# A change to a kernel

A Trainium2 kernel in Tile. Each change is traced through the code before it is run; then its result is given, and at the end why.

## The inputs

The reference program's inputs, by name, type and shape:

~~~text
x: float32 [128, 128, 512]
adj: float32 [128, 128, 128]
L0_gnn_W: float32 [8, 512, 64]
L0_gnn_b: float32 [8, 64]
L0_gnn_a_self: float32 [8, 64]
L0_gnn_a_neigh: float32 [8, 64]
L1_gnn_W1: float32 [1024, 512]
L1_gnn_b1: float32 [1024]
L1_gnn_gamma: float32 [1024]
L1_gnn_beta: float32 [1024]
L1_gnn_W2: float32 [512, 1024]
L1_gnn_b2: float32 [512]
~~~

## The kernel

This version passes the check below. Lines that stand in the diff are not repeated here, as marked.

~~~python
from contextlib import ExitStack
import concourse.bass as bass
import concourse.tile as tile
from concourse import mybir
from concourse.masks import make_identity
from concourse._compat import with_exitstack
F32 = mybir.dt.float32
AF = mybir.ActivationFunctionType
ALU = mybir.AluOpType
AX = mybir.AxisListType
EPS = 1e-5
# ... lines 12 to 17 stand in the diff
    tc: tile.TileContext,
    x: bass.AP,
    adj: bass.AP,
    w0: bass.AP,
    b0: bass.AP,
    a_self: bass.AP,
    a_neigh: bass.AP,
    w1t: bass.AP,
    b1: bass.AP,
    gamma: bass.AP,
    beta: bass.AP,
    w2t: bass.AP,
    b2: bass.AP,
    out: bass.AP,
):
    nc = tc.nc
    G, N, F = x.shape
    P = 128
    DH = w1t.shape[1]
    H = 8
    U = F // H
# ... lines 39 to 65 stand in the diff
        return t
# ... lines 67 to 317 stand in the diff
):
    import numpy as np
    import concourse.bacc as bacc
    from concourse.bass_utils import run_bass_kernel_spmd
    w0 = np.asarray(L0_gnn_W)
    host = {
        "x": x,
        "adj": adj,
        "w0": w0.transpose(1, 0, 2).reshape(w0.shape[1], -1),
        "b0": np.asarray(L0_gnn_b).reshape(-1),
        "a_self": np.asarray(L0_gnn_a_self).reshape(-1),
        "a_neigh": np.asarray(L0_gnn_a_neigh).reshape(-1),
        "w1t": np.asarray(L1_gnn_W1).T,
        "b1": L1_gnn_b1,
        "gamma": L1_gnn_gamma,
        "beta": L1_gnn_beta,
        "w2t": np.asarray(L1_gnn_W2).T,
        "b2": L1_gnn_b2,
    }
    nc = bacc.Bacc("TRN2", target_bir_lowering=False, num_devices=1)
    arrays, args = {}, []
    for name, a in host.items():
        a = np.ascontiguousarray(a)
        arrays[f"in_{name}_dram"] = a
        args.append(
            nc.dram_tensor(
                f"in_{name}_dram", a.shape, mybir.dt.from_np(a.dtype), kind="ExternalInput"
            ).ap()
        )
    shape = tuple(np.shape(x))
    args.append(nc.dram_tensor("out_0_dram", shape, F32, kind="ExternalOutput").ap())
    with tile.TileContext(nc) as tc:
        kernel_body(tc, *args)
    r = run_bass_kernel_spmd(nc, [arrays], core_ids=[0])
    return r.results[0]["out_0_dram"]
~~~

## The check

Each version is built for the chip and then run in the instruction-level simulator with its race detector on. The run must end, and the outputs must be finite and agree with the reference within bounds. A version can fail by a data race, a semaphore race, a deadlock, NaN or inf, wrong values, a read of memory that it has not written, or a refusal by the build. The simulator fills memory that was never written with NaN and refuses most reads of bytes that still belong to an earlier tile. Tile gives a tile its slot at its first write; tiles of one tag take their slots in the order in which the code first writes them, while other ready work may be reordered; a deadlock over slots is found when the kernel is built. The race detector takes semaphore waits and drains, with what follows from them, as order. Queue order serves between TensorE's matmuls and transposes, except in the row-tile case below; on another engine it does not order a compute instruction's write after an earlier compute instruction's read, whatever the distance. It also counts as data races, when nothing orders them, two engines on one PSUM bank and 32-partition quadrant, reads included; two matmuls from different row tiles of one tiling mode into one bank and quadrant; and two Pool instructions in which different Q7 cores both read or both write the same 16 partitions, the cores being counted from each operand's start partition. A wait on an engine's compute instruction covers its earlier compute instructions. Most reads of SBUF or PSUM bytes last written under another tensor's name are refused, padding included.

## Change 1, to the kernel above

~~~diff
--- before.py
+++ after.py
@@ -12,6 +12,13 @@
 SLOPE = 0.2
 BIG = 1e10
 TINY = 1.1754944e-38
+def ACTV(nc, out, in_, func, **kw):
+    if func==AF.Prelu:
+        a=kw.pop('alpha')
+        nc.scalar.activation(out, in_, AF.Identity, **kw)
+        nc.vector.scalar_tensor_tensor(out, out, a, out, op0=ALU.mult, op1=ALU.max)
+    else:
+        nc.scalar.activation(out, in_, func, **kw)
 @with_exitstack
 def kernel_body(
     ctx: ExitStack,
@@ -39,27 +46,38 @@
     KF = F // P
     KH = DH // P
     HALF = 512
-    HH = HALF // N
-    assert N == P and F == HALF and DH == 2 * HALF and H == 2 * HH
-    SROW = 32
-    KE = SROW + H
+    QU = HALF // 2
+    HH = H // 2
+    assert N == P and F == HALF and DH == 2 * HALF and H * N == 2 * HALF and G % 2 == 0
+    PAIRS = G // 2
     const = ctx.enter_context(tc.tile_pool(name="const", bufs=1))
-    work = ctx.enter_context(tc.tile_pool(name="work", bufs=2))
+    work = ctx.enter_context(tc.tile_pool(name="work", bufs=1))
     small = ctx.enter_context(tc.tile_pool(name="small", bufs=4))
+    dram = ctx.enter_context(tc.tile_pool(name="dram", bufs=3, space=bass.MemoryType.DRAM))
     psum = ctx.enter_context(tc.tile_pool(name="psum", bufs=8, space=bass.MemoryType.PSUM))
     def bank(name):
         return psum.tile([P, HALF], F32, tag="bank", name=name)
     st = {}
-    def load(g):
-        s = st[g] = {}
-        s["x"] = work.tile([P, F], F32, tag="x", name=f"x_{g}", bufs=6)
-        s["a"] = work.tile([P, N], F32, tag="a", name=f"a_{g}", bufs=4)
-        nc.sync.dma_start(s["x"], x[g])
-        nc.sync.dma_start(s["a"], adj[g])
-    AHEAD = 3
+    def load(p):
+        s = st[p] = {}
+        gs = slice(2 * p, 2 * p + 2)
+        s["a"] = work.tile([P, 2, N], F32, tag="a", name=f"a_{p}", bufs=2)
+        nc.sync.dma_start(s["a"], adj[gs].rearrange("g n e -> n g e"))
+        s["w"] = work.tile([P, 2, N], F32, tag="w", name=f"w_{p}")
+        for g in range(2):
+            nc.sync.dma_start(s["w"][:, g, :], adj[2 * p + g, 0, :].partition_broadcast(P))
+        s["x"] = work.tile([P, 2, F], F32, tag="x", name=f"x_{p}", bufs=3)
+        nc.sync.dma_start(s["x"], x[gs].rearrange("g n f -> n g f"))
     load(0)
-    w0_sb = const.tile([P, KF, F], F32, name="w0_sb")
-    nc.sync.dma_start(w0_sb, w0.rearrange("(k p) c -> p k c", p=P))
+    def block(dst, ap, i, j, rows, cols):
+        nc.sync.dma_start(
+            dst, ap[i * rows:(i + 1) * rows, j * cols:(j + 1) * cols]
+            .rearrange("(k p) c -> p k c", p=P)
+        )
+    w0_sb = const.tile([P, 7, KF // 2, QU], F32, name="w0_sb")
+    w0_12 = work.tile([P, KF // 2, QU], F32, tag="y2", name="w0_12")
+    for dst, i, j in ((w0_sb[:, 0], 0, 0), (w0_12, 0, 1), (w0_sb[:, 1], 1, 0), (w0_sb[:, 2], 1, 1)):
+        block(dst, w0, i, j, F // 2, QU)
     def spread(ap, n, name):
         t = const.tile([P, n], F32, name=name)
         nc.scalar.dma_start(t, ap.partition_broadcast(P))
@@ -67,251 +85,530 @@
     an_bc = spread(a_neigh, F, "an_bc")
     as_bc = spread(a_self, F, "as_bc")
     b0_bc = spread(b0, F, "b0_bc")
-    load(1)
-    w1_sb = const.tile([P, KF, DH], F32, name="w1_sb")
-    nc.sync.dma_start(w1_sb, w1t.rearrange("(k p) c -> p k c", p=P))
-    b1_bc = spread(b1, DH, "b1_bc")
-    g_bc = spread(gamma, DH, "g_bc")
-    be_bc = spread(beta, DH, "be_bc")
     b2_bc = spread(b2, F, "b2_bc")
-    load(2)
-    w2_sb = const.tile([P, KH, F], F32, name="w2_sb")
-    nc.sync.dma_start(w2_sb, w2t.rearrange("(k p) c -> p k c", p=P))
+    bw_bc = const.tile([P, F], F32, name="bw_bc")
+    b1_sb = const.tile([P, KH], F32, name="b1_sb")
+    gb = const.tile([P, 2, KH], F32, name="gb")
+    for t, ap in ((b1_sb, b1), (gb[:, 0, :], gamma), (gb[:, 1, :], beta)):
+        nc.scalar.dma_start(t, ap.rearrange("(k p) -> p k", p=P))
+    w1_sb = const.tile([P, 7, KF // 2, HALF], F32, name="w1_sb")
+    staged = work.tile([P, 2, DH], F32, tag="h", name="staged")
+    w1_21 = staged[:, 0, :].rearrange("p (k c) -> p k c", k=KF // 2)
+    for dst, i, j in ((w1_sb[:, 0], 0, 0), (w1_21, 0, 1), (w1_sb[:, 1], 1, 0), (w1_sb[:, 2], 1, 1)):
+        block(dst, w1t, i, j, F // 2, HALF)
+    w2_sb = const.tile([P, 7, KH // 2, QU + 1], F32, name="w2_sb")
+    w2_12 = staged[:, 1, :].rearrange("p (k c) -> p k c", k=KH // 2)
+    w2_blocks = ((w2_sb[:, 0, :, :QU], 0, 0), (w2_12, 0, 1), (w2_sb[:, 1, :, :QU], 1, 0),
+                 (w2_sb[:, 2, :, :QU], 1, 1))
+    for dst, i, j in w2_blocks:
+        block(dst, w2t, i, j, DH // 2, QU)
     ident = const.tile([P, P], F32, name="ident")
     make_identity(nc, ident)
-    mhalf = const.tile([P, 1], F32, name="mhalf")
+    mhalf = const.tile([P, 2], F32, name="mhalf")
     nc.gpsimd.memset(mhalf, -0.5)
-    wa = const.tile([P, KF, KE], F32, name="wa")
-    nc.gpsimd.memset(wa, 0.0)
-    for a_bc, c0 in ((an_bc, 0), (as_bc, SROW)):
-        for k in range(KF):
-            prod = work.tile([P, H, U], F32, tag="prod", name=f"prod_{c0}_{k}")
-            nc.vector.tensor_mul(prod.rearrange("p h u -> p (h u)"), w0_sb[:, k, :], a_bc)
-            nc.vector.tensor_reduce(wa[:, k, c0:c0 + H], prod, AX.X, ALU.add)
-    lhs_aug, rhs_aug = [], []
-    for n in range(2):
-        l = const.tile([KE, N], F32, name=f"lhs_aug{n}")
-        nc.gpsimd.memset(l[0:SROW], 1.0)
-        r = const.tile([KE, H, N], F32, name=f"rhs_aug{n}")
-        nc.gpsimd.memset(r[0:SROW], 0.0)
-        nc.gpsimd.tensor_copy(
-            r[SROW:KE], ident[SROW:KE, SROW:KE].unsqueeze(2).to_broadcast([H, H, N])
-        )
-        lhs_aug.append(l)
-        rhs_aug.append(r)
-    def rstd_of(var, name):
-        ve = small.tile([P, 1], F32, tag="ve", name=f"ve_{name}")
-        nc.vector.tensor_scalar(ve, var, EPS, None, op0=ALU.add)
-        rs = small.tile([P, 1], F32, tag="rs", name=f"rs_{name}")
-        nc.gpsimd.tensor_tensor(rs, ve, mhalf, op=ALU.pow)
-        return rs
-    def moments(t, n, name):
-        q = n // HALF
-        stats = small.tile([P, q, 6], F32, tag=f"stats{q}", name=f"stats_{name}")
-        for i in range(q):
-            nc.vector.bn_stats(stats[:, i, :], t[:, i * HALF:(i + 1) * HALF])
-        mv = small.tile([P, 2], F32, tag="mv", name=f"mv_{name}")
-        nc.vector.bn_aggr(mv, stats.rearrange("p q s -> p (q s)"))
-        return mv
-    def s1_transpose(g):
-        s = st[g]
-        pt = bank(f"pt_{g}")
-        for k in range(KF):
-            nc.tensor.transpose(pt[:, k * P:(k + 1) * P], s["x"][:, k * P:(k + 1) * P], ident)
-        pa = bank(f"pa_{g}")
-        nc.tensor.transpose(pa[:, :N], s["a"], ident)
-        xT = s["xT"] = work.tile([P, KF, N], F32, tag="xT", name=f"xT_{g}")
-        nc.scalar.copy(xT.rearrange("p k n -> p (k n)"), pt)
-        hT = s["hT"] = work.tile([P, N], F32, tag="hT", name=f"hT_{g}")
-        deg = small.tile([P, 1], F32, tag="deg", name=f"deg_{g}")
+    mean1 = const.tile([P, 1], F32, name="mean1")
+    nc.gpsimd.memset(mean1, 1.0 / DH)
+    fts = []
+    for i in range(2):
+        t = const.tile([P, 2, H, U + 1], F32, name=f"ft{i}")
+        nc.gpsimd.memset(t[:, :, :, U:], 1.0)
+        fts.append(t)
+    def second_sums(eng, w, b12):
+        b11, b21, b22, t4, t1, t2, t3 = (w[i] for i in range(7))
+        eng.tensor_tensor(t1, b12, b11, op=ALU.subtract)
+        eng.tensor_tensor(t2, b22, t1, op=ALU.subtract)
+        eng.tensor_tensor(t3, b22, b12, op=ALU.subtract)
+        eng.tensor_tensor(t4, b21, t2, op=ALU.subtract)
+    def prepare_first():
+        second_sums(nc.vector, [w0_sb[:, i] for i in range(7)], w0_12)
+    def prepare_hidden():
+        a11, a12, a22, s1, s2, s3, s4 = (w1_sb[:, i] for i in range(7))
+        nc.gpsimd.tensor_tensor(s1, w1_21, a22, op=ALU.add)
+        nc.gpsimd.tensor_tensor(s2, s1, a11, op=ALU.subtract)
+        nc.gpsimd.tensor_tensor(s3, a11, w1_21, op=ALU.subtract)
+        nc.gpsimd.tensor_tensor(s4, a12, s2, op=ALU.subtract)
+    def prepare_output():
+        gbs = const.tile([P, KH, 2], F32, name="gbs")
+        nc.vector.tensor_scalar(gbs[:, :, 0], gb[:, 0, :], 1.0 / DH, None, op0=ALU.mult)
+        nc.vector.tensor_copy(gbs[:, :, 1], gb[:, 1, :])
+        pv = [bank(f"pv{j}") for j in range(2)]
+        for blk, i, j in w2_blocks:
+            for k in range(KH // 2):
+                nc.tensor.matmul(
+                    pv[j][:2, :QU], gbs[:, i * KH // 2 + k, :], blk[:, k, :],
+                    start=(i == 0 and k == 0), stop=(i == 1 and k == KH // 2 - 1),
+                )
+        sums = const.tile([2, F], F32, name="sums")
+        for j in range(2):
+            nc.vector.tensor_copy(sums[:, j * QU:(j + 1) * QU], pv[j][:2, :QU])
+        sums_d = dram.tile([2, F], F32, tag="sums_d", name="sums_d")
+        nc.scalar.dma_start(sums_d, sums)
+        gw = work.tile([P, F], F32, tag="y2", name="gw")
+        for c, t in ((0, gw), (1, bw_bc)):
+            nc.scalar.dma_start(t, sums_d[c].partition_broadcast(P))
+        for blk, i, j in w2_blocks:
+            for k in range(KH // 2):
+                c = i * KH // 2 + k
+                nc.vector.scalar_tensor_tensor(
+                    blk[:, k, :], blk[:, k, :], gb[:, 0, c:c + 1], gw[:, j * QU:(j + 1) * QU],
+                    op0=ALU.mult, op1=ALU.subtract,
+                )
+        second_sums(nc.vector, [w2_sb[:, i, :, :QU] for i in range(7)], w2_12)
+        for i in (0, 1, 5):
+            nc.vector.memset(w2_sb[:, i, :, QU:], 1.0 / DH)
+    steps = []
+    def step(lag, time):
+        def keep(fn):
+            steps.append((time, len(steps), lag, fn))
+            return fn
+        return keep
+    def at(lag, time, fn, *args):
+        step(lag, time)(lambda p, s: fn(p, s, *args))
+    def chain(kind, lag, times, side, multiply, widths):
+        w, w1 = widths
+        tag = f"chain{w1}"
+        def product(p, s, i):
+            where, start = {1: ("X", 1), 2: ("Y", 1), 6: ("X", 0), 5: ("W", 1), 7: ("X", 0),
+                            4: ("X", 0), 3: ("W", 0)}[i]
+            if start:
+                s[kind, where] = bank(f"{kind}{where}_{p}")
+            multiply(s, i, s[kind, where], start)
+        def copy(p, s, i):
+            n = w1 if i < 2 else w
+            t = s[kind, i] = work.tile([P, w1], F32, tag=f"{tag}_{i}", name=f"{kind}{i}_{p}")
+            nc.scalar.copy(t[:, :n], s[kind, "X"][:, :n])
+        for i, t in zip((1, 2, 6, 5, 7, 4, 3), times):
+            at(lag, t, product, i)
+        for i, t in enumerate(times[7:]):
+            at(lag, t, copy, i)
+    @step(0, 33.0)
+    def nodes(p, s):
+        a = s["a"]
+        dd = small.tile([P, 2], F32, tag="dd", name=f"dd_{p}")
+        junk = work.tile([P, N], F32, tag="junk", name=f"junk_{p}")
+        for g in range(2):
+            nc.vector.scalar_tensor_tensor(
+                junk, a[:, g, :], 0.0, s["w"][:, g, :], op0=ALU.not_equal, op1=ALU.mult,
+                accum_out=dd[:, g:g + 1],
+            )
+        dn = small.tile([P, 2], F32, tag="dn", name=f"dn_{p}")
+        nc.vector.tensor_scalar(dn, dd, TINY, None, op0=ALU.max)
+        nc.vector.reciprocal(dn, dn)
+        nc.vector.scalar_tensor_tensor(dn, dd, 0.0, dn, op0=ALU.is_gt, op1=ALU.mult)
+        s["hD"] = work.tile([P, 2, N], F32, tag="hD", name=f"hD_{p}")
+        for g in range(2):
+            nc.vector.tensor_scalar(
+                s["hD"][:, g, :], a[:, g, :], 0.0, dn[:, g:g + 1], op0=ALU.not_equal, op1=ALU.mult
+            )
+    @step(0, 36.0)
+    def mask(p, s):
+        s["neg"] = work.tile([P, 2, N], F32, tag="neg", name=f"neg_{p}", bufs=2)
+        nc.gpsimd.tensor_scalar(s["neg"], s["a"], -1.0, BIG, op0=ALU.add, op1=ALU.mult)
+    @step(1, 1.75)
+    def transposes(p, s):
+        s["pt"] = []
+        for g in range(2):
+            t = bank(f"pt_{p}_{g}")
+            for k in range(KF):
+                nc.tensor.transpose(
+                    t[:, k * P:(k + 1) * P], s["x"][:, g, k * P:(k + 1) * P], ident
+                )
+            s["pt"].append(t)
+        s["pa"] = bank(f"pa_{p}")
+        for i, t in enumerate((s["a"], s["hD"])):
+            for g in range(2):
+                c = (2 * i + g) * N
+                nc.tensor.transpose(s["pa"][:, c:c + N], t[:, g, :], ident)
+    def x_evict(p, s, g):
+        if g == 0:
+            s["xT"] = work.tile([P, 2, KF, N], F32, tag="xT", name=f"xT_{p}")
+        nc.scalar.copy(s["xT"][:, g].rearrange("p k n -> p (k n)"), s["pt"][g])
+    at(1, 2.6, x_evict, 0)
+    at(1, 3.2, x_evict, 1)
+    @step(1, 3.8)
+    def d_evict(p, s):
+        s["hDT"] = work.tile([P, 2, N], F32, tag="hDT", name=f"hDT_{p}")
+        nc.scalar.copy(s["hDT"].rearrange("p g n -> p (g n)"), s["pa"][:, 2 * N:])
+    @step(1, 3.3)
+    def edges(p, s):
+        deg = small.tile([P, 2], F32, tag="deg", name=f"deg_{p}")
+        hT = work.tile([P, 2, N], F32, tag="hT", name=f"hT_{p}")
+        for g in range(2):
+            nc.vector.tensor_scalar(
+                hT[:, g, :], s["pa"][:, g * N:(g + 1) * N], 0.0, None, op0=ALU.not_equal,
+                op1=ALU.add, accum_out=deg[:, g:g + 1],
+            )
+        nc.vector.tensor_scalar(deg, deg, 1.0, None, op0=ALU.max)
+        nc.vector.reciprocal(deg, deg)
+        s["hB"] = work.tile([P, 2, N], F32, tag="hB", name=f"hB_{p}")
+        for g in range(2):
+            nc.vector.tensor_scalar(
+                s["hB"][:, g, :], hT[:, g, :], deg[:, g:g + 1], None, op0=ALU.mult
+            )
+    @step(1, 24.94)
+    def propagator(p, s):
+        s["pd"] = bank(f"pd_{p}")
+        for g in range(2):
+            nc.tensor.matmul(
+                s["pd"][:, g * N:(g + 1) * N], s["hB"][:, g, :], s["hDT"][:, g, :],
+                start=True, stop=True,
+            )
+    @step(1, 25.8)
+    def r_evict(p, s):
+        s["R"] = work.tile([P, 2, N], F32, tag="R", name=f"R_{p}", bufs=3)
+        nc.scalar.copy(s["R"].rearrange("p g n -> p (g n)"), s["pd"][:, :2 * N])
+    def first_sums(s, key, name, a, i, engine, tag):
+        if i == 0:
+            shape = list(a[0][0].shape)
+            s[key] = work.tile([P, 4] + shape[1:], F32, tag=tag, name=name)
+        t = s[key]
+        in0, in1, op = (
+            (a[1][0], a[1][1], ALU.add), (t[:, 0], a[0][0], ALU.subtract),
+            (a[0][0], a[1][0], ALU.subtract), (a[0][1], t[:, 1], ALU.subtract),
+        )[i]
+        engine.tensor_tensor(t[:, i], in0, in1, op=op)
+    def halves(t, n):
+        return [[t[:, g, :n], t[:, g, n:]] for g in range(2)]
+    def x_sums(p, s, i):
+        first_sums(s, "xS", f"xS_{p}", halves(s["xT"], KF // 2), i, nc.gpsimd, "xS")
+    for i in range(4):
+        at(1, 10.4 + 0.65 * i, x_sums, i)
+    def rows_product(s, i, a, sums, w, n, nk, extra, to, start):
+        lhs = {1: a[0][0], 2: a[0][1], 3: sums[:, 3], 4: a[1][1], 5: sums[:, 0], 6: sums[:, 1],
+               7: sums[:, 2]}[i]
+        rhs = w[:, {1: 0, 2: 1, 3: 2, 4: 3, 5: 4, 6: 5, 7: 6}[i]]
+        n += extra if i in (1, 2, 6) else 0
+        for k in range(nk):
+            nc.tensor.matmul(
+                to[:, :n], lhs[:, k, :], rhs[:, k, :n], start=bool(start) and k == 0,
+                stop=(k == nk - 1), skip_group_check=True,
+            )
+    def feature(s, i, to, start):
+        rows_product(s, i, halves(s["xT"], KF // 2), s["xS"], w0_sb, QU, KF // 2, 0, to, start)
+    chain("pf", 1, (17.06, 17.94, 18.81, 19.69, 20.56, 23.19, 24.06, 18.0, 19.75, 21.55), 0,
+          feature, (QU, QU + 1))
+    def by_head(t):
+        return t[:, :QU].rearrange("p (h u) -> p h u", h=HH)
+    def f_sum(p, s, g, j, i, where):
+        ft = s["ft"] = fts[p % 2]
+        dst = ft[:, g, j * HH:(j + 1) * HH, :U]
+        if i is None:
+            nc.scalar.copy(dst, by_head(s["pf", where]))
+        else:
+            nc.vector.tensor_tensor(dst, by_head(s["pf", i]), by_head(s["pf", where]), op=ALU.add)
+    at(1, 18.95, f_sum, 0, 0, 0, "Y")
+    at(1, 22.1, f_sum, 1, 1, 2, "W")
+    at(1, 25.0, f_sum, 0, 1, 1, "W")
+    at(1, 25.4, f_sum, 1, 0, None, "X")
+    def product(p, s, g, c):
+        if (g, c) == (0, 0):
+            s["sc"] = small.tile([P, 2, 2, H], F32, tag="sc", name=f"sc_{p}")
+        t = s["prod", g, c] = work.tile([P, H, U], F32, tag="prod", name=f"prod_{p}_{g}{c}", bufs=2)
+        nc.gpsimd.tensor_tensor(
+            t, s["ft"][:, g, :, :U], (an_bc, as_bc)[c].rearrange("p (h u) -> p h u", h=H),
+            op=ALU.mult,
+        )
+    def score(p, s, g, c):
+        nc.vector.tensor_reduce(s["sc"][:, c, g, :], s["prod", g, c], AX.X, ALU.add)
+    at(1, 25.5, product, 0, 0)
+    at(1, 26.8, product, 1, 0)
+    at(1, 28.0, product, 0, 1)
+    at(1, 29.3, product, 1, 1)
+    at(1, 27.0, score, 0, 0)
+    at(1, 28.3, score, 1, 0)
+    at(1, 31.0, score, 0, 1)
+    at(1, 31.8, score, 1, 1)
+    @step(1, 32.35)
+    def transpose_scores(p, s):
+        s["pr"] = bank(f"pr_{p}")
+        nc.tensor.transpose(
+            s["pr"][:2 * H, :N], s["sc"][:, 0].rearrange("p g h -> p (g h)"), ident
+        )
+    @step(1, 32.6)
+    def spread_rows(p, s):
+        rows = work.tile([2 * H, N], F32, tag="rows", name=f"rows_{p}")
+        nc.vector.tensor_copy(rows, s["pr"][:2 * H, :N])
+        rd = dram.tile([2, H, N], F32, tag="rd", name=f"rd_{p}")
+        nc.sync.dma_start(rd.rearrange("g h n -> (g h) n"), rows)
+        s["nb"] = work.tile([P, 2, H, N], F32, tag="nb", name=f"nb_{p}")
+        for g in range(2):
+            nc.sync.dma_start(
+                s["nb"][:, g].rearrange("p h n -> p (h n)"),
+                rd[g].rearrange("h n -> (h n)").partition_broadcast(P),
+            )
+    def masked(p, s, g, q):
+        t = s["nb"][:, g, q * HH:(q + 1) * HH, :]
+        nc.gpsimd.tensor_tensor(
+            t, t, s["neg"][:, g, None, :].to_broadcast([P, HH, N]), op=ALU.add
+        )
+    def leaky(p, s, g, q):
+        for h in range(q * HH, (q + 1) * HH):
+            t = s["nb"][:, g, h, :]
+            ACTV(nc, t, t, AF.Prelu, bias=s["sc"][:, 1, g, h:h + 1], alpha=SLOPE)
+    def largest(p, s, g, q):
+        if (g, q) == (0, 0):
+            s["nm"] = small.tile([P, 2, H], F32, tag="nm", name=f"nm_{p}")
+        hs = slice(q * HH, (q + 1) * HH)
+        nc.vector.tensor_reduce(
+            s["nm"][:, g, hs], s["nb"][:, g, hs, :], AX.X, ALU.max, negate=True
+        )
+    def exponential(p, s, g, q):
+        for h in range(q * HH, (q + 1) * HH):
+            t = s["nb"][:, g, h, :]
+            ACTV(nc, t, t, AF.Exp, bias=s["nm"][:, g, h:h + 1])
+    for (g, q), tm, tl, tx, te in (
+        ((0, 0), 0.0, 3.9, 5.5, 12.5), ((0, 1), 1.3, 5.8, 7.6, 13.8),
+        ((1, 0), 3.9, 7.2, 10.5, 15.1), ((1, 1), 5.2, 9.2, 11.5, 16.4),
+    ):
+        at(2, tm, masked, g, q)
+        at(2, tl, leaky, g, q)
+        at(2, tx, largest, g, q)
+        at(2, te, exponential, g, q)
+    @step(2, 21.44)
+    def e_transpose(p, s):
+        for g in range(2):
+            for q in range(2):
+                t = s["pet", g, q] = bank(f"pet_{p}_{g}{q}")
+                for h in range(HH):
+                    nc.tensor.transpose(
+                        t[:, h * N:(h + 1) * N], s["nb"][:, g, q * HH + h, :], ident
+                    )
+    def e_evict(p, s, g, q):
+        if (g, q) == (0, 0):
+            s["eT"] = work.tile([P, 2, H, N], F32, tag="eT", name=f"eT_{p}")
+        copy = (nc.scalar.copy, nc.vector.tensor_copy)[q]
+        copy(
+            s["eT"][:, g, q * HH:(q + 1) * HH, :].rearrange("p h n -> p (h n)"), s["pet", g, q]
+        )
+    at(2, 22.3, e_evict, 0, 0)
+    at(2, 22.6, e_evict, 0, 1)
+    at(2, 23.3, e_evict, 1, 0)
+    at(2, 23.4, e_evict, 1, 1)
+    def attend(p, s, g):
+        for q in range(2):
+            t = s["pav", g, q] = bank(f"pav_{p}_{g}{q}")
+            for h in range(HH):
+                nc.tensor.matmul(
+                    t[:, h * (U + 1):(h + 1) * (U + 1)], s["eT"][:, g, q * HH + h, :],
+                    s["ft"][:, g, q * HH + h, :], start=True, stop=True,
+                )
+    at(2, 25.4, attend, 0)
+    at(2, 27.1, attend, 1)
+    def attended(p, s, g):
+        if g == 0:
+            s["y"] = work.tile([P, 2, F], F32, tag="y", name=f"y_{p}")
+        rden = small.tile([P, 2, HH], F32, tag="rden", name=f"rden_{p}_{g}")
+        for q in range(2):
+            t = s["pav", g, q][:, :HH * (U + 1)].rearrange("p (h u) -> p h u", h=HH)
+            nc.vector.reciprocal(rden[:, q, :], t[:, :, U])
+            nc.vector.tensor_tensor(
+                s["y"][:, g, q * QU:(q + 1) * QU].rearrange("p (h u) -> p h u", h=HH),
+                t[:, :, :U], rden[:, q, :].unsqueeze(2).to_broadcast([P, HH, U]), op=ALU.mult,
+            )
+    at(2, 27.7, attended, 0)
+    at(2, 29.1, attended, 1)
+    def add_bias(p, s, g):
+        nc.gpsimd.tensor_tensor(s["y"][:, g, :], s["y"][:, g, :], b0_bc, op=ALU.add)
+    at(2, 30.5, add_bias, 0)
+    at(2, 31.8, add_bias, 1)
+    def residual(p, s, g):
+        y = s["y"][:, g, :]
+        nc.vector.scalar_tensor_tensor(y, y, 0.0, s["x"][:, g, :], op0=ALU.max, op1=ALU.add)
+        moments(p, s, "a", y, g)
+    def moments(p, s, key, t, g):
+        if g == 0:
+            s["mv", key] = small.tile([P, 2, 2], F32, tag="mv", name=f"mv{key}_{p}")
+        stats = small.tile([P, 6], F32, tag="stats", name=f"stats{key}_{p}_{g}")
+        nc.vector.bn_stats(stats, t)
+        nc.vector.bn_aggr(s["mv", key][:, g, :], stats)
+        if g == 1:
+            ve = small.tile([P, 2], F32, tag="ve", name=f"ve{key}_{p}")
+            nc.vector.tensor_scalar(ve, s["mv", key][:, :, 1], EPS, None, op0=ALU.add)
+            s["rs", key] = small.tile([P, 2], F32, tag="rs", name=f"rs{key}_{p}")
+            nc.gpsimd.tensor_tensor(s["rs", key], ve, mhalf, op=ALU.pow)
+    def normalize(s, key, t, g):
         nc.vector.tensor_scalar(
-            hT, pa[:, :N], 0.0, None, op0=ALU.not_equal, op1=ALU.add, accum_out=deg
-        )
-        ew = s["ew"] = small.tile([P, 1], F32, tag="ew", name=f"ew_{g}")
-        nc.vector.tensor_copy(ew, pa[:, 0:1])
-        nc.vector.tensor_scalar(deg, deg, 1.0, None, op0=ALU.max)
-        be = small.tile([P, 1], F32, tag="be", name=f"be_{g}")
-        nc.vector.reciprocal(be, deg)
-        hb = s["hb"] = work.tile([P, N], F32, tag="hb", name=f"hb_{g}")
-        nc.scalar.activation(hb, hT, AF.Copy, scale=be)
-        neg = s["neg"] = work.tile([P, N], F32, tag="neg", name=f"neg_{g}")
-        nc.gpsimd.tensor_scalar(neg, s["a"], -1.0, BIG, op0=ALU.add, op1=ALU.mult)
-    def s2_features(g):
-        s = st[g]
-        l, r = lhs_aug[g % 2], rhs_aug[g % 2]
-        pe = bank(f"pe_{g}")
+            t, t, s["mv", key][:, g, 0:1], s["rs", key][:, g:g + 1], op0=ALU.subtract,
+            op1=ALU.mult,
+        )
+    at(2, 32.9, residual, 0)
+    at(2, 34.3, residual, 1)
+    @step(2, 37.0)
+    def first_output(p, s):
+        for g in range(2):
+            normalize(s, "a", s["y"][:, g, :], g)
+    def skip(p, s, g):
+        if g == 0:
+            s["o"] = work.tile([P, 2, F], F32, tag="o", name=f"o_{p}", bufs=2)
+        nc.vector.scalar_tensor_tensor(
+            s["o"][:, g, :], s["y"][:, g, :], 2.0, b2_bc, op0=ALU.mult, op1=ALU.add
+        )
+    at(3, 9.0, skip, 0)
+    at(3, 9.8, skip, 1)
+    def propagate(p, s, g):
+        t = s["pz", g] = bank(f"pz_{p}_{g}")
         for k in range(KF):
             nc.tensor.matmul(
-                pe[:KE, :N], wa[:, k, :], s["xT"][:, k, :], start=(k == 0), stop=(k == KF - 1)
-            )
-        nc.scalar.copy(l[SROW:KE], pe[SROW:KE, :N])
-        nc.vector.tensor_mul(
-            r[0:H],
-            pe[0:H, None, :N].to_broadcast([H, H, N]),
-            ident[0:H, 0:H].unsqueeze(2).to_broadcast([H, H, N]),
-        )
-        pd = bank(f"pd_{g}")
-        nc.tensor.matmul(pd[:, :N], s["hT"], s["hb"], start=True, stop=True)
-        nc.tensor.matmul(pd[:, N:N + 1], s["hT"], s["ew"], start=True, stop=True)
-        sm = s["S"] = work.tile([P, N], F32, tag="S", name=f"S_{g}", bufs=4)
-        nc.scalar.copy(sm, pd[:, :N])
-        dn = small.tile([P, 1], F32, tag="dn", name=f"dn_{g}")
-        nc.vector.tensor_scalar(dn, pd[:, N:N + 1], TINY, None, op0=ALU.max)
-        nc.vector.reciprocal(dn, dn)
-        dd = s["D"] = small.tile([P, 1], F32, tag="D", name=f"D_{g}")
+                t[:, k * N:(k + 1) * N], s["y"][:, g, k * P:(k + 1) * P], s["R"][:, g, :],
+                start=True, stop=True,
+            )
+    at(3, 0.0, propagate, 0)
+    at(3, 0.9, propagate, 1)
+    def z_evict(p, s, g):
+        if g == 0:
+            s["zT"] = work.tile([P, 2, KF, N], F32, tag="zT", name=f"zT_{p}")
+        nc.scalar.copy(s["zT"][:, g].rearrange("p k n -> p (k n)"), s["pz", g])
+    at(3, 1.1, z_evict, 0)
+    at(3, 1.95, z_evict, 1)
+    def z_sums(p, s, i):
+        if i == 0:
+            s["zS"] = work.tile([P, 4, KF // 2, N], F32, tag="zS", name=f"zS_{p}")
+        b, t = halves(s["zT"], KF // 2), s["zS"]
+        in0, in1 = ((b[1][0], b[0][0]), (b[1][1], t[:, 0]), (b[1][1], b[1][0]),
+                    (b[0][1], t[:, 1]))[i]
+        nc.gpsimd.tensor_tensor(t[:, i], in0, in1, op=ALU.subtract)
+    for i, t in enumerate((2.6, 3.25, 6.5, 8.0)):
+        at(3, t, z_sums, i)
+    def hidden(s, i, to, start):
+        w = w1_sb[:, {1: 0, 2: 1, 3: 6, 4: 2, 5: 3, 6: 4, 7: 5}[i]]
+        b, t = halves(s["zT"], KF // 2), s["zS"]
+        rhs = {1: b[0][0], 2: b[0][1], 3: b[1][1], 4: t[:, 3], 5: t[:, 0], 6: t[:, 1],
+               7: t[:, 2]}[i]
+        for m in range(KH // 2):
+            for k in range(KF // 2):
+                nc.tensor.matmul(
+                    to[:, m * N:(m + 1) * N], w[:, k, m * P:(m + 1) * P], rhs[:, k, :],
+                    start=bool(start) and m == 0 and k == 0, stop=(k == KF // 2 - 1),
+                    skip_group_check=True,
+                )
+    chain("ph", 3, (3.06, 4.81, 6.56, 8.31, 10.06, 13.56, 15.31, 5.0, 8.5, 11.85), 1, hidden,
+          (HALF, HALF))
+    def hid(s, g, q):
+        return s["h"][:, g, q * KH // 2:(q + 1) * KH // 2, :]
+    def h_sum(p, s, g, q, i, where):
+        if where == "Y":
+            s["h"] = work.tile([P, 2, KH, N], F32, tag="h", name=f"h_{p}")
+        nc.vector.tensor_tensor(
+            hid(s, g, q).rearrange("p k n -> p (k n)"), s["ph", i], s["ph", where], op=ALU.add
+        )
+    at(3, 6.8, h_sum, 0, 0, 0, "Y")
+    at(3, 12.6, h_sum, 1, 1, 2, "W")
+    at(3, 17.3, h_sum, 1, 0, 1, "W")
+    def relu(p, s, g, q):
+        dst = hid(s, g, q)
+        src = dst
+        if (g, q) == (0, 1):
+            src = s["ph", "X"].rearrange("p (k n) -> p k n", n=N)
+        for k in range(KH // 2):
+            c = q * KH // 2 + k
+            ACTV(nc, dst[:, k, :], src[:, k, :], AF.Relu, bias=b1_sb[:, c:c + 1])
+    at(3, 18.4, relu, 1, 1)
+    at(3, 20.2, relu, 0, 1)
+    at(3, 24.0, relu, 1, 0)
+    at(3, 26.2, relu, 0, 0)
+    def square(p, s, g, q):
+        if (g, q) == (0, 0):
+            s["sq"] = work.tile([P, 2, KH, N], F32, tag="sq", name=f"sq_{p}")
+        ACTV(nc,
+            s["sq"][:, g, q * KH // 2:(q + 1) * KH // 2, :], hid(s, g, q), AF.Square
+        )
+    for i, (g, q) in enumerate(((0, 0), (0, 1), (1, 0), (1, 1))):
+        at(3, 27.5 + 0.6 * i, square, g, q)
+    def squares(p, s, g):
+        if g == 0:
+            s["ss"] = work.tile([P, 2, N], F32, tag="ss", name=f"ss_{p}")
+        nc.vector.tensor_reduce(
+            s["ss"][:, g, :], s["sq"][:, g].rearrange("p k n -> p n k"), AX.X, ALU.add
+        )
+    at(3, 35.6, squares, 0)
+    at(3, 35.7, squares, 1)
+    def h_sums(p, s, i):
+        first_sums(s, "hS", f"hS_{p}", halves(s["h"], KH // 2), i,
+                   nc.vector if i < 2 else nc.gpsimd, "hS")
+    at(3, 25.5, h_sums, 0)
+    at(3, 30.1, h_sums, 1)
+    at(3, 33.0, h_sums, 2)
+    at(3, 34.3, h_sums, 3)
+    def weigh(s, i, to, start):
+        rows_product(s, i, halves(s["h"], KH // 2), s["hS"], w2_sb, QU, KH // 2, 1, to, start)
+    chain("py", 3, (28.9, 30.63, 32.4, 34.1, 35.9, 38.2, 39.95, 30.7, 34.2, 37.7), 0, weigh,
+          (QU, QU + 1))
+    def y_sum(p, s, g, j, i, where):
+        n = QU
+        if where == "Y":
+            s["y2"] = work.tile([P, 2, 2, QU + 1], F32, tag="y2", name=f"y2_{p}")
+            n += 1
+        dst = s["y2"][:, g, j, :n]
+        if i is None:
+            nc.scalar.copy(dst, s["py", where][:, :n])
+        else:
+            nc.vector.tensor_tensor(dst, s["py", i][:, :n], s["py", where][:, :n], op=ALU.add)
+    at(3, 32.55, y_sum, 0, 0, 0, "Y")
+    at(3, 38.2, y_sum, 1, 1, 2, "W")
+    at(4, 0.1, y_sum, 0, 1, 1, "W")
+    at(3, 40.0, y_sum, 1, 0, None, "X")
+    @step(3, 37.65)
+    def sum_squares(p, s):
+        s["pm"] = bank(f"pm_{p}")
+        for g in range(2):
+            nc.tensor.matmul(
+                s["pm"][:, g:g + 1], s["ss"][:, g, :], mean1, start=True, stop=True
+            )
+    @step(3, 38.7)
+    def h_rstd(p, s):
+        m2 = small.tile([P, 2], F32, tag="m2", name=f"m2_{p}")
+        for g, m in enumerate((s["y2"][:, 0, 0, QU:], s["py", 1][:, QU:])):
+            nc.vector.tensor_tensor(m2[:, g:g + 1], m, m, op=ALU.mult)
+        ve = small.tile([P, 2], F32, tag="ve", name=f"veh_{p}")
+        nc.vector.tensor_tensor(ve, s["pm"][:, :2], m2, op=ALU.subtract)
+        nc.vector.tensor_scalar(ve, ve, 0.0, EPS, op0=ALU.max, op1=ALU.add)
+        s["rs", "h"] = small.tile([P, 2], F32, tag="rs", name=f"rsh_{p}")
+        nc.gpsimd.tensor_tensor(s["rs", "h"], ve, mhalf, op=ALU.pow)
+    def y_scale(p, s, g):
+        t = s["y2"][:, g, :, :QU]
         nc.vector.scalar_tensor_tensor(
-            dd, pd[:, N:N + 1], 0.0, dn, op0=ALU.is_gt, op1=ALU.mult
-        )
-        pf = bank(f"pf_{g}")
-        for k in range(KF):
-            nc.tensor.matmul(
-                pf, s["xT"][:, k, :], w0_sb[:, k, :], start=(k == 0), stop=(k == KF - 1)
-            )
-        ft = s["ft"] = work.tile([P, F], F32, tag="ft", name=f"ft_{g}", bufs=3)
-        nc.scalar.copy(ft, pf)
-    def s3_softmax(g):
-        s = st[g]
-        l, r = lhs_aug[g % 2], rhs_aug[g % 2]
-        d = work.tile([P, H, N], F32, tag="d", name=f"d_{g}")
-        ps = []
-        for q in range(2):
-            p = bank(f"ps_{g}_{q}")
-            nc.tensor.matmul(
-                p, l, r[:, q * HH:(q + 1) * HH, :].rearrange("r h n -> r (h n)"),
-                start=True, stop=True,
-            )
-            ps.append(p)
-        for q in range(2):
-            dq = d[:, q * HH:(q + 1) * HH, :].rearrange("p h n -> p (h n)")
-            nc.scalar.activation(dq, ps[q], AF.Copy, scale=SLOPE)
-            nc.vector.tensor_max(dq, ps[q], dq)
-            nc.gpsimd.tensor_tensor(
-                d[:, q * HH:(q + 1) * HH, :], d[:, q * HH:(q + 1) * HH, :],
-                s["neg"][:, None, :].to_broadcast([P, HH, N]), op=ALU.add,
-            )
-        nmax = small.tile([P, H], F32, tag="nmax", name=f"nmax_{g}")
-        for q in range(2):
-            nc.vector.tensor_reduce(
-                nmax[:, q * HH:(q + 1) * HH], d[:, q * HH:(q + 1) * HH, :], AX.X, ALU.max,
-                negate=True,
-            )
-        den = small.tile([P, H], F32, tag="den", name=f"den_{g}")
-        e = s["e"] = work.tile([P, H, N], F32, tag="e", name=f"e_{g}")
-        for h in range(H):
-            nc.scalar.activation(
-                e[:, h, :], d[:, h, :], AF.Exp, bias=nmax[:, h:h + 1], accum_out=den[:, h:h + 1]
-            )
-        rd = s["rden"] = small.tile([P, H], F32, tag="rden", name=f"rden_{g}")
-        nc.vector.reciprocal(rd, den)
-    def s4_transpose(g):
-        s = st[g]
-        eT = s["eT"] = work.tile([P, H, N], F32, tag="eT", name=f"eT_{g}")
-        for q in range(2):
-            p = bank(f"pet_{g}_{q}")
-            for h in range(HH):
-                nc.tensor.transpose(p[:, h * N:(h + 1) * N], s["e"][:, q * HH + h, :], ident)
-            dst = eT[:, q * HH:(q + 1) * HH, :].rearrange("p h n -> p (h n)")
-            if q:
-                nc.vector.tensor_copy(dst, p)
-            else:
-                nc.scalar.copy(dst, p)
-    def s5_attend(g):
-        s = st[g]
-        p = bank(f"pav_{g}")
-        for h in range(H):
-            nc.tensor.matmul(
-                p[:, h * U:(h + 1) * U], s["eT"][:, h, :], s["ft"][:, h * U:(h + 1) * U],
-                start=True, stop=True,
-            )
-        y = work.tile([P, F], F32, tag="y", name=f"y_{g}")
-        nc.vector.tensor_mul(
-            y.rearrange("p (h u) -> p h u", h=H),
-            p.rearrange("p (h u) -> p h u", h=H),
-            s["rden"].unsqueeze(2).to_broadcast([P, H, U]),
-        )
-        nc.gpsimd.tensor_tensor(y, y, b0_bc, op=ALU.add)
-        nc.vector.scalar_tensor_tensor(y, y, 0.0, s["x"], op0=ALU.max, op1=ALU.add)
-        mv = moments(y, F, f"a{g}")
-        rs = rstd_of(mv[:, 1:2], f"a{g}")
-        x1 = s["x1"] = work.tile([P, F], F32, tag="x1", name=f"x1_{g}")
-        nc.vector.tensor_scalar(x1, y, mv[:, 0:1], rs, op0=ALU.subtract, op1=ALU.mult)
-        res = s["res"] = work.tile([P, F], F32, tag="res", name=f"res_{g}")
-        nc.vector.scalar_tensor_tensor(res, x1, 2.0, b2_bc, op0=ALU.mult, op1=ALU.add)
-    def s6_propagate(g):
-        s = st[g]
-        p = bank(f"pz_{g}")
-        for k in range(KF):
-            nc.tensor.matmul(
-                p[:, k * N:(k + 1) * N], s["x1"][:, k * P:(k + 1) * P], s["S"],
-                start=True, stop=True,
-            )
-        zT = s["zT"] = work.tile([P, KF, N], F32, tag="zT", name=f"zT_{g}")
-        nc.scalar.copy(zT.rearrange("p k n -> p (k n)"), p)
-    def s7_hidden(g):
-        s = st[g]
-        h = s["h"] = work.tile([P, DH], F32, tag="h", name=f"h_{g}")
-        for q in range(2):
-            cols = slice(q * HALF, (q + 1) * HALF)
-            p = bank(f"ph_{g}_{q}")
-            for k in range(KF):
-                nc.tensor.matmul(
-                    p, s["zT"][:, k, :], w1_sb[:, k, cols], start=(k == 0), stop=(k == KF - 1)
-                )
-            nc.vector.scalar_tensor_tensor(
-                h[:, cols], p, s["D"], b1_bc[:, cols], op0=ALU.mult, op1=ALU.add
-            )
-            nc.scalar.activation(h[:, cols], h[:, cols], AF.Relu)
-        mv = moments(h, DH, f"h{g}")
-        rs = rstd_of(mv[:, 1:2], f"h{g}")
-        for q in range(2):
-            cols = slice(q * HALF, (q + 1) * HALF)
-            nc.vector.scalar_tensor_tensor(
-                h[:, cols], h[:, cols], mv[:, 0:1], g_bc[:, cols],
-                op0=ALU.subtract, op1=ALU.mult,
-            )
-            nc.vector.scalar_tensor_tensor(
-                h[:, cols], h[:, cols], rs, be_bc[:, cols], op0=ALU.mult, op1=ALU.add
-            )
-    def s8_propagate(g):
-        s = st[g]
-        uT = s["uT"] = work.tile([P, KH, N], F32, tag="uT", name=f"uT_{g}")
-        per = HALF // N
-        for q in range(2):
-            p = bank(f"pu_{g}_{q}")
-            for k in range(per):
-                c = q * per + k
-                nc.tensor.matmul(
-                    p[:, k * N:(k + 1) * N], s["h"][:, c * P:(c + 1) * P], s["S"],
-                    start=True, stop=True,
-                )
-            dst = uT[:, q * per:(q + 1) * per, :].rearrange("p k n -> p (k n)")
-            if q:
-                nc.vector.tensor_copy(dst, p)
-            else:
-                nc.scalar.copy(dst, p)
-    def s9_output(g):
-        s = st.pop(g)
-        p = bank(f"py_{g}")
-        for k in range(KH):
-            nc.tensor.matmul(
-                p, s["uT"][:, k, :], w2_sb[:, k, :], start=(k == 0), stop=(k == KH - 1)
-            )
-        o = work.tile([P, F], F32, tag="o", name=f"o_{g}", bufs=3)
-        nc.vector.scalar_tensor_tensor(o, p, s["D"], s["res"], op0=ALU.mult, op1=ALU.add)
-        mv = moments(o, F, f"o{g}")
-        rs = rstd_of(mv[:, 1:2], f"o{g}")
-        nc.vector.tensor_scalar(o, o, mv[:, 0:1], rs, op0=ALU.subtract, op1=ALU.mult)
-        nc.sync.dma_start(out[g], o)
-    order = (
-        (s6_propagate, 2), (s4_transpose, 1), (s1_transpose, 0), (s7_hidden, 2),
-        (s2_features, 0), (s3_softmax, 0), (s8_propagate, 2), (s5_attend, 1), (s9_output, 2),
-    )
-    for t in range(G + 2):
-        if AHEAD <= t + AHEAD - 1 < G:
-            load(t + AHEAD - 1)
-        for stage, lag in order:
-            if 0 <= t - lag < G:
-                stage(t - lag)
+            t, t, s["rs", "h"][:, g:g + 1], bw_bc.rearrange("p (j c) -> p j c", j=2),
+            op0=ALU.mult, op1=ALU.add,
+        )
+    at(4, 0.6, y_scale, 1)
+    at(4, 1.3, y_scale, 0)
+    def output(p, s, g):
+        s["pq", g] = bank(f"pq_{p}_{g}")
+        nc.tensor.matmul(
+            s["pq", g], s["R"][:, g, :], s["y2"][:, g, :, :QU], start=True, stop=True
+        )
+    at(4, 11.81, output, 0)
+    at(4, 12.7, output, 1)
+    def o_sum(p, s, g):
+        t = s["o"][:, g, :]
+        nc.vector.tensor_tensor(t, t, s["pq", g], op=ALU.add)
+    def o_stats(p, s, g):
+        moments(p, s, "o", s["o"][:, g, :], g)
+    at(4, 13.4, o_sum, 0)
+    at(4, 14.1, o_sum, 1)
+    at(4, 14.8, o_stats, 0)
+    at(4, 15.6, o_stats, 1)
+    @step(4, 19.6)
+    def o_norm(p, s):
+        for g in range(2):
+            normalize(s, "o", s["o"][:, g, :], g)
+        nc.sync.dma_start(
+            out[2 * p:2 * p + 2].rearrange("g n f -> n g f"), s["o"]
+        )
+    steps.sort(key=lambda e: e[:2])
+    last = max(lag for _, _, lag, _ in steps)
+    with tc.manual_schedule():
+        prepare_first()
+        for t in range(PAIRS + last):
+            if 0 < t < PAIRS:
+                load(t)
+            for _, _, lag, fn in steps:
+                if 0 <= t - lag < PAIRS:
+                    fn(t - lag, st[t - lag])
+            if t == 1:
+                prepare_hidden()
+                prepare_output()
+            st.pop(t - last, None)
 def kernel(
     x, adj, L0_gnn_W, L0_gnn_b, L0_gnn_a_self, L0_gnn_a_neigh,
     L1_gnn_W1, L1_gnn_b1, L1_gnn_gamma, L1_gnn_beta, L1_gnn_W2, L1_gnn_b2,
~~~

### Trace

1. Hunks in order.
- Hunk 1: adds `ACTV`; Prelu becomes ScalarE Identity plus a VectorE `scalar_tensor_tensor` max, in place.
- Hunk 2: graph pairs; `work` default bufs 1; a DRAM pool; `load` adds `w` (broadcast of `adj[.,0,:]`); `w0_sb` [P,7,2,256]; `w0_12` under tag "y2".
- Hunk 3: seven-product weight blocks `w1_sb`, `w2_sb`, `staged` under tag "h", `fts`, `prepare_*`, timed steps with lags 0 to 4, `chain` banks X/Y/W in tag "bank" (8 slots); the steps and `prepare_*` are called inside `tc.manual_schedule()`.

2. SBUF per partition, bytes.
- const: w0_sb 14336; four spreads and bw_bc 10240; b1_sb 32; gb 64; w1_sb 28672; w2_sb 7·4·257·4 = 28784; ident 512; fts 2·4160; gbs 64; sums 2048; mhalf, mean1 12. Sum about 93100.
- work: a 2048, w 1024, x 12288, y2 2056, h 8192, chain257 3·1028, chain512 3·2048, junk 512, hD 1024, neg 2048, xT 4096, hDT/hT/hB 3072, R 3072, xS 4096, prod 4096, rows 512, nb 8192, eT 8192, y 4096, o 8192, zT 4096, zS 4096, sq 8192, ss 1024, hS 8192. Sum about 111640.
- small: under 2 KB of data, more with padding.
- Total about 206 to 208 KB against about 208 KiB = 212992 usable. The margin is roughly 5 KB before padding; it fits narrowly.

3. Single-slot tags, order of first write against last read.
- "y2": w0_12 (read by `prepare_first`), gw (written and read after t=1), y2_0 first written at t=3, 32.55. y2_p last read by `output` at 12.7 of t=p+4, before y2_{p+1} at 32.55 of that trip.
- "h": staged is read after t=1; h_0 written at t=3, 6.8. h_p last read by product 4 of "py" at 38.2.
- a (bufs 2): a_t written at the start of t, a_{t-1} read at 1.75. x (bufs 3): x_{t-2} read at 34.3 of t, three alive.
- nb_p written at 32.6 of t=p+1; nb_{p-1} last read at 21.44 of the same trip. y_p written 27.7; y_{p-1} last read 9.8. o bufs 2, R bufs 3 (written 25.8 of p+1, read 12.7 of p+4, slot reused 25.8 of p+4).
- chain257_1: pf copy at 19.75, read 25.0; py copy at 34.2, read 38.7 and 0.1 of the next trip, before the next 19.75. No tag is reclaimed ahead of its reader.

4. Banks alive in a steady trip. At 0.0: pyW carried (freed 0.1), pz0, pz1. At 1.75: pz1, pt0, pt1, pa. At 21.44: phX (read until 20.2, freed), pfX, pfW, four pet: six. At 17.06 to 18.8: phX, phW (freed 17.3), pfX, pfY. At 25.4: pfX freed, pd, two pav; 27.1 two more. From 28.9: pyX, pyY, pr, pyW, pm. The count stays at or under 8, so no slot deadlock appears.

5. Chain accumulation. X gets products 1 (start), 6, 7, 4; copies sit between them at 18.0, 19.75, 21.55. In `hidden`, `start=bool(start) and m == 0 and k == 0` puts first_mm on one matmul only; later m write disjoint columns. The Trainium skill, PSUM — Partial Sum Buffer, names this as a working idiom, and allows a synchronised read in mid-group. Winograd form: X = P1, P1+P6, +P7, −P4 with t4 = b21 − t2 carrying the sign; W = P5, then P5+P3. C11 = copy0+Y, C22 = copy2+W(P5), C12 = copy1+W(P5+P3), C21 = X. This matches `f_sum` and `y_sum`. `h_sum` swaps g and q for the transposed roles, consistently with `prepare_hidden`.

6. The extra column in "py". Slots 0, 1, 5 get 1/DH. P1+P2 column gives the mean of h for graph 0, read from `y2[:, 0, 0, QU:]`. P1+P6 column: a11 + (a21+a22−a11) gives the mean for graph 1, read from copy 1. Both columns are written, since n = 257 for i in (1, 2, 6) and for copies 0 and 1. In "pf", `copy` uses `n = w1 if i < 2`, with widths (QU, QU + 1), so `nc.scalar.copy(t[:, :257], s["pf","X"][:, :257])`. But `feature` passes extra = 0: `rows_product(..., QU, KF // 2, 0, to, start)`, so product 1 writes `to[:, :256]` only. Does anyone write column 256 of `pfX_p`? Products 6, 7, 4 also stop at 256. No instruction writes it under that name.

7. Follow that read. First trip: t=1, p=0, time 18.0, copy 0 reads `pfX_0[:, :257]`. The `pv` banks come after the steps of t=1. So pfX_0 sits either in a fresh bank, where column 256 was never written, or in a released pt or pa bank, where column 256 was last written under another name (pt and pa fill all 512 columns). In the second case the check refuses the read outright. In the first case the value is NaN copied into column 256 of chain257_0, which `by_head` never reads (`t[:, :QU]`); it is still a read of unwritten memory. By p=1 or 2 all eight banks have been cycled, and pfX lands on a bank whose column 256 belongs to an earlier tile, which is refused. The fault is met on every schedule.

8. Instructions before that read, for an earlier fault.
- `nodes`: accum_out on `scalar_tensor_tensor`, `junk` written twice by VectorE; Tile orders it.
- `edges` reads `pa[:, :256]` on VectorE at 3.3, `d_evict` reads `pa[:, 256:]` on ScalarE at 3.8: one bank, one tensor, which Tile serialises.
- The DMA for `b1_sb` with "(k p) -> p k" has a strided last dim, 1024 element descriptors, under the descriptor limit; whether the builder accepts a non-contiguous last dim is not shown by the printed lines.
- `prepare_output`: the pv matmuls run j=0, 1, 0, 1 in separate banks, each with start on i=0, k=0. VectorE ops take at most one PSUM input in `f_sum`, `h_sum`, `y_sum`, `o_sum`, `h_rstd`. GpSimd operands are all SBUF.
- The `output` matmul takes a strided rhs of 2×256, N = 512, one bank.

9. Remaining places. `fts` column U is memset to 1.0 before `attend`, four heads of 65 fit in 260 columns. `rd` is written by DMA then read by DMA, both on a DRAM tile that Tile tracks. `relu(0,0)` at 26.2 precedes `square` at 27.5, but `h_sums` 0 at 25.5 reads only h[1], finished at 18.4 and 24.0. `bw_bc` holds β·W2, used in `y_scale` before R is applied. No second certain fault shows here.

10. Weighing. Space is tight but forms a fit; a build refusal over padding or the strided DMAs stays possible. The certain fault is the 257-column ScalarE copy from `pfX`, whose column 256 no matmul of that tile writes. The forecast is a refused read of unwritten or foreign bytes, with NaN as a lesser alternative on the first trip.

Verdict before the run: it reads memory that it has not written, or goes out of bounds (chance of passing: 6 in 100).

### Result

The version read memory that it had not written, or went out of bounds.

~~~text
RuntimeError: Attempt to read data for psum tensor pfX_0_180 (id: 4) accessed memory that's partially uninitialized
~~~

## Trying a fix

Steps 6 and 7 found this fault: `pfX_0` in the message is the "pf" X bank of pair 0, read to 257 columns by copy 0. The copy's width must follow the product's extra column, which only "py" has; the shared 257-column tiles can stay, costing no space.

~~~diff
--- before.py
+++ after.py
@@ -175,5 +175,5 @@
             multiply(s, i, s[kind, where], start)
         def copy(p, s, i):
-            n = w1 if i < 2 else w
+            n = w1 if kind == "py" and i < 2 else w
             t = s[kind, i] = work.tile([P, w1], F32, tag=f"{tag}_{i}", name=f"{kind}{i}_{p}")
             nc.scalar.copy(t[:, :n], s[kind, "X"][:, :n])
~~~

The "pf" copies now read the 256 columns that products 1 and 6 write, and `f_sum` needs no more. "py" keeps its mean column for `y_sum` and `h_rstd`, and "ph" has equal widths. No tag, slot, bank or step time changes, so the build should succeed as before. The remaining risk is a later fault, in the values or as a race, which the early stop hid; the product signs and copy times check out on paper. Chance of passing: 85 in 100.

The patched version passed the check.

The patched version passed whole, which bears out the 256-column "pf" copy and shows that no later fault was hidden behind it. The patch cures the fault, adds no order and gives up no overlap or part of the change; the 257-column tiles stay. `y_sum` and `h_rstd` still read a column that `weigh` writes, and no other printed place needs mending. The patched version was not run on a chip.

## Why change 1 failed

The deciding rule is the check's: a read of PSUM that was never written is refused, even where the value is thrown away later. Before the change, each copy out of a bank took only columns that its own matmuls or transposes had filled, as in `nc.scalar.copy(ft, pf)`.

On a chip (not run) the stale word would land in column 256 of the copy tile, which `by_head` drops with `t[:, :QU]`, so only the checker objects.

The trace in hindsight. The forecast was right. Step 6 decided it by setting the 257-column copy against the 256 columns that `feature` writes.

Step 2 is false at "y2 2056": the largest tile of that tag is `[P, 2, 2, QU + 1]`, 4112 bytes, so the work sum is about 113700, not 111640.

The first run settles step 7: the read was refused as uninitialized in pair 0, so the NaN copy that the step describes did not come about. That both versions were built settles the space doubt and the strided-DMA doubt of steps 8 and 10.

To carry over. When one helper both accumulates into a PSUM bank and copies it out with a width parameter, compare for each caller the columns copied with the columns its matmuls write. A spare column that one caller needs may have no writer in another.
